# A change to a kernel

A Trainium2 kernel in raw Bass. Each change is traced through the code before it is run; then its result is given, and at the end why.

## The inputs

From the reference program:

~~~python
kernel_name = 'mk_xattn_ffn_d1_seqx_r4_23e59d'
~~~

The reference program's inputs, by name, type and shape:

~~~text
x: float32 [8, 256, 256]
ctx_768: float32 [8, 256, 192]
L0_xattn_Wq: float32 [256, 256]
L0_xattn_Wk: float32 [256, 192]
L0_xattn_Wv: float32 [256, 192]
L0_xattn_Wo: float32 [256, 256]
L0_xattn_bo: float32 [256]
L0_ffn_gw: float32 [256, 32]
L0_ffn_gb: float32 [32]
L0_ffn_w1: float32 [32, 256, 128]
L0_ffn_b1: float32 [32, 128]
L0_ffn_w3: float32 [32, 256, 128]
L0_ffn_b3: float32 [32, 128]
L0_ffn_w2: float32 [32, 128, 256]
L0_ffn_b2: float32 [32, 256]
L0_ffn_sw1: float32 [256, 256]
L0_ffn_sb1: float32 [256]
L0_ffn_sw3: float32 [256, 256]
L0_ffn_sb3: float32 [256]
L0_ffn_sw2: float32 [256, 256]
L0_ffn_sb2: float32 [256]
~~~

## The kernel

This version passes the check below. Parts that the changes do not touch are left out, as marked.

~~~python
from contextlib import ExitStack
import concourse.bass as bass
from concourse import mybir
F32 = mybir.dt.float32
F32R = mybir.dt.float32r
BF16 = mybir.dt.bfloat16
I32 = mybir.dt.int32
U16 = mybir.dt.uint16
U32 = mybir.dt.uint32
ALU = mybir.AluOpType
ACT = mybir.ActivationFunctionType
X = mybir.AxisListType.X
P = 128
BATCHES, LQ, D = 8, 256, 256
DKV = 192
HEADS, HD = 4, 64
TOKENS = BATCHES * LQ
TPB = LQ // P
TILES = TOKENS // P
KD = D // P
KC = DKV // 2
EXPERTS, INTER, TOPK = 32, 128, 4
# ... lines 23 to 26 left out
REGION = P + TOKENS
DISPATCH_ROWS = EXPERTS * REGION
ROW = D + 2 * EXPERTS
UNROLL = 6
HALF_STEP = UNROLL // 2
SLOT_TILES = -(-((TOKENS * TOPK + EXPERTS * (P - 1)) // P) // UNROLL) * UNROLL
LAST = SLOT_TILES // UNROLL - 1
LEAST = -(-(TOKENS * TOPK // P) // UNROLL) - 2
OUT_ROWS = TOKENS
# ... lines 36 to 44 stand in the diff
class Steps:
    def __init__(self, eng, sem):
        self.eng, self.sem, self.base, self.n, self.at = eng, sem, 0, 0, {}
    def body(self, base):
        self.base, self.n, self.at = base, 0, {}
    def did(self, ins, name):
        ins.then_inc(self.sem, 1)
        self.n += 1
        self.at[name] = self.n
    def count(self, name):
        return self.base + self.at[name]
    def need(self, name):
        self.eng.wait_ge(self.sem, self.count(name))
def spread(ap, axis, n):
    ap = ap.unsqueeze(axis)
    shape = list(ap.shape)
    shape[axis] = n
    return ap.to_broadcast(shape)
def product3(pe, y, stationary, moving, start, stop):
    for n, (w, x) in enumerate(((0, 0), (0, 1), (1, 0))):
        ins = pe.matmul(y, stationary[w], moving[x], start=start and n == 0, stop=stop and n == 2)
    return ins
def run_slots(eng, steps, slot, begin=lambda i, final=0: None):
    more, whole = steps
    assert LEAST * UNROLL >= 8
    begin(0)
    for u in range(-2, UNROLL):
        slot(0, u)
    with eng.Fori(1, LAST) as i:
        with eng.If(i < more + LEAST):
            begin(i)
            for u in range(UNROLL):
                slot(i, u)
    begin(more, UNROLL)
# ... lines 79 to 81 left out
    with eng.Else():
        for u in range(UNROLL + 3):
            slot(more, u, UNROLL)
def values(eng, regs, row, last):
    eng.load(regs, row)
    return [eng.snap(r, min_val=0, max_val=last) for r in regs]
def steps_of(eng, steps):
    return [eng.value_load(steps[0:1, n:n + 1], min_val=0, max_val=LAST - LEAST) for n in range(2)]
class TileExperts:
# ... lines 91 to 94 left out
    def move(self, to, of):
        self.eng.reg_mov(self.at[to], self.at[of])
        self.held[to] = self.eng.snap(self.at[to], min_val=0, max_val=WORD_MAX)
    def load(self, to, row):
        self.held[to], = values(self.eng, [self.at[to]], self.words[0:1, bass.ds(row, 1)], WORD_MAX)
# ... lines 100 to 109 left out
    def of(self, u, d):
        n = u + d
        return (self.held[n // UNROLL] >> (16 * (n % UNROLL // 3) + 5 * (n % 3))) & (EXPERTS - 1)
def lies(i, u, d, final):
    return not (isinstance(i, int) and i * UNROLL + u + d < 0) and not (final and u + d >= final)
def ring(i, u, d, final):
    past = LEAST if final else 0
    return i * UNROLL + (past * UNROLL + u + d), (u + d) % UNROLL, i + (past + (u + d) // UNROLL)
def build(nc, a, out):
    with ExitStack() as ctx:
        def sb(name, shape, dt=F32):
            return ctx.enter_context(nc.sbuf_tensor(name, shape, dt))
        places = {}
        def slab(name, size):
            room = sb(name, [P, size])
            places[name] = nc.sbuf_base - 4 * size
            return room
        def within(name, shape, place, first):
            return nc.alloc_sbuf_tensor_at(name, [P, *shape], F32R, offset=places[place] + 4 * first)
        def sem(name):
            return ctx.enter_context(nc.semaphore(name))
        dispatch = nc.dram_tensor("dispatch", [DISPATCH_ROWS + IDLE * P, ROW], F32, kind="Internal").ap()
        shares = nc.dram_tensor("shares", [SHARES + (EXPERTS + IDLE) * P, D], F32, kind="Internal").ap()
        W13 = KD * 2 * INTER
        EC = EXPERTS // BATCHES
# ... lines 135 to 141 stand in the diff
        sw13_low = sb("sw13_low", [P, KD, 2 * SHARED], F32R)
        sw2_high = sb("sw2_high", [P, KS, D], F32R)
        sw2_low = sb("sw2_low", [P, KS, D], F32R)
        sb13 = sb("sb13", [P, 2 * KS])
        b13 = sb("b13", [P, 2, EXPERTS])
        b2 = sb("b2", [EXPERTS + 1, D])
        gw = sb("gw", [P, KD, EXPERTS])
        gb = sb("gb", [P, EXPERTS])
        bo = slab("bo", D)
        bo_parts = sb("bo_parts", [P, D], BF16)
        part_rows = sb("part_rows", [P, P], BF16)
# ... lines 153 to 159 stand in the diff
        earlier = sb("earlier", [P, P], BF16)
        ones = sb("ones", [P, P], BF16)
        lower = sb("lower", [P, GROUPS, GROUPS])
        iota_e = sb("iota_e", [P, EXPERTS])
        region0 = sb("region0", [P, EXPERTS])
        iota_p = sb("iota_p", [P, 1])
        cw = sb("cw", [P, TILES, EXPERTS + 1])
        rstd1 = sb("rstd1", [P, TILES])
        nmr1 = sb("nmr1", [P, TILES])
        mv1 = sb("mv1", [P, TILES, 2])
        st1 = sb("st1", [P, TILES, 6])
        rsq = sb("rsq", [P, 2, TILES])
# ... lines 172 to 186 left out
        xn = part(TPB, D)
# ... lines 188 to 190 left out
        v_sb = part(2, 2, D)
        probs = part(TPB, HEADS, LQ)
        pT = part(TPB, 2, HEADS, P)
        att = part(TPB, D)
# ... lines 195 to 197 left out
        e_w13 = part(UNROLL, W13)
# ... lines 199 to 201 left out
        e_x = shared_in[:, 0:UNROLL * ROW].rearrange("p (r d) -> p r d", r=UNROLL)
        e_y = shared_in[:, UNROLL * ROW:UNROLL * (ROW + D)].rearrange("p (r d) -> p r d", r=UNROLL)
        E_X_CHUNKS = -(-UNROLL * ROW // (KD * LQ))
        work = slab("work", 4 * KD * D + 2 * TPB * ROW + KD * LQ)
# ... lines 206 to 215 left out
        e_meta = work[:, 2048:2048 + UNROLL]
        e_weight, e_index = e_x[:, :, D:D + EXPERTS], e_x[:, :, D + EXPERTS:ROW]
# ... lines 218 to 224 left out
        wk_high, wk_low, wv_high, wv_low = (within(n, [KD, D], "w", late0 + at) for n, at in
                                            (("wk_high", 2048), ("wk_low", 2560), ("wv_high", 3072), ("wv_low", 3584)))
        sw13 = w_slab[:, late0 + 4608:late0 + 5632].rearrange("p (k n) -> p k n", k=KD)
        sw2 = w_slab[:, late0 + 5632:late0 + 6144].rearrange("p (k n) -> p k n", k=KS)
# ... lines 229 to 251 left out
        beats = sb("beats", [P, TPB, GROUPS, GROUPS])
        ties = sb("ties", [P, TPB, GROUPS, GROUPS])
        grank = sb("grank", [P, TPB, GROUPS])
        keep = sb("keep", [P, TPB, GROUPS])
        keep1 = sb("keep1", [P, TPB, GROUPS])
# ... lines 257 to 263 stand in the diff
        base = sb("base", [P, EXPERTS])
        rowof = sb("rowof", [P, TPB, EXPERTS])
        row_now = sb("row_now", [P, TPB, TOPK])
        slot_now = sb("slot_now", [P, 2, TPB * TOPK], U32)
        cnt = nc.alloc_sbuf_tensor_at("cnt", [P, 3, PAD + EXPERTS], F32, offset=places["bo"])
        cnti = nc.alloc_sbuf_tensor_at("cnti", [P, EXPERTS], I32, offset=places["bo"] + 4 * 3 * (PAD + EXPERTS))
        cols = nc.alloc_sbuf_tensor_at("cols", [P, 4], F32, offset=places["bo"] + 4 * (3 * PAD + 4 * EXPERTS))
        table = nc.alloc_sbuf_tensor_at("table", [1, 2, P], I32, offset=places["picked"])
        packed = nc.alloc_sbuf_tensor_at("packed", [1, 2 * BODIES + 2], U16, offset=places["picked"])
# ... lines 273 to 278 stand in the diff
        psF = ctx.enter_context(nc.psum_tensor("psF", [P, 3, 512], F32))
        psG = ctx.enter_context(nc.psum_tensor("psG", [P, 512], F32))
        names = """x0_in x1_in xr_in wk_in wv_in wq_in wo_in gate_in bias_in shared_in w_in
            consts v_steps p_steps padding_ready
            norm1 xn_ready xnT_psum xnT_ready q_psum k_psum v_psum q_ready k_ready v_ready
            scores_psum nmax_ready probs_ready pT_psum pT_ready att_psum att_ready attT_psum
            attT_ready proj_psum bias_split x1_ready xn2_ready xn2T_psum xn2T_ready xn2T_kept
            gate_psum gate_max gate_exp groups_kept masked_ready chosen_ready rank_psum rank_taken slots_ready
            cw_kept steps_ready table_cols table_psum table_ready padding_in
# ... lines 288 to 291 left out
            meta_copied shares_landed y_summed out_done""".split()
        s = {n: sem(n) for n in names}
        scattered = sem("scattered")
        ctx_in = [sem(f"ctx_in{i}") for i in range(2)]
        top_ready = [sem(f"top_ready{j}") for j in range(TPB)]
        stats_ready = [sem(f"stats_ready{j}") for j in range(TPB)]
# ... lines 298 to 305 stand in the diff
        def shared_bank(c, m):
            if c == 0:
                return psS[:, 0, :] if m else psF[:, 0, :]
            return psS[:, 2 * (c % 2) + m, :]
        def hidden_bank(u):
            return psF[:, 0, 0:2 * P] if u % 3 == 2 else psS[:, 2 + u % 3, 0:2 * P]
        def y_bank(u):
            return psG[:, 0:D] if u % 3 == 0 else psF[:, u % 3, 0:D]
        def attT_bank(b):
            return psF[:, 2, :] if isinstance(b, int) and b == BATCHES - 1 else psF[:, 0, :]
        def proj_bank(b, j):
            last = isinstance(b, int) and b == BATCHES - 1
            return psF[:, 1 if j else 2 if last else 0, 0:D]
        block = ctx.enter_context(nc.Block())
        ds = bass.ds
        MID = (2, BATCHES - 2)
        @block.sync
        def _(sp):
            xv = a["x"].rearrange("(t p) d -> p t d", p=P)
            def context(b, par):
                sp.dma_start(ctx_now[0:KC, par], a["ctxT"][:, :, ds(b * LQ, LQ)]).then_inc(ctx_in[par], 16)
# ... lines 327 to 334 left out
            sp.dma_start(bo[:, :], a["bo"].partition_broadcast(P)).then_inc(s["bias_in"], 16)
# ... lines 336 to 343 left out
            def expert_weights(b):
                sp.dma_start(w[:, ds(b * EC, EC), :], a["w"][:, ds(b * EC, EC), :]).then_inc(s["w_in"], 16)
            fronts = dispatch[0:DISPATCH_ROWS].rearrange("(e r) d -> r e d", e=EXPERTS)[0:P]
            def expert_padding(b):
                sp.dma_start(fronts[:, ds(b * EC, EC), :], spread(padding[:, :], 1, EC)).then_inc(s["padding_in"], 16)
            sp.wait_ge(s["padding_ready"], 3)
            idle = dispatch[DISPATCH_ROWS:, :].rearrange("(i p) d -> p i d", p=P)
            sp.dma_start(idle[:, :, 0:D + EXPERTS], spread(padding[:, 0:D + EXPERTS], 1, IDLE)).then_inc(s["padding_in"], 16)
            sp.dma_start(idle[:, :, D + EXPERTS:ROW], idle_index[:, :, :]).then_inc(s["padding_in"], 16)
# ... lines 353 to 363 left out
            row_regs = [sp.alloc_register(f"row{r}") for r in range(UNROLL)]
            def load(i, past=0, first=0, last=UNROLL - 1):
                rows = values(sp, row_regs[first:last + 1], table[0:1, 1, ds(i * UNROLL + (past * UNROLL + first), last + 1 - first)], DISPATCH_ROWS + (IDLE - 1) * P)
                for r in range(first, last + 1):
                    if not isinstance(i, int):
                        sp.wait_ge(s["meta_copied"], i * UNROLL + (past * UNROLL + r - UNROLL + 1))
                    sp.dma_start(e_x[:, r, :], dispatch[ds(rows[r - first], P), :]).then_inc(rows_in[r], 16)
# ... lines 371 to 374 left out
            sp.wait_ge(scattered, 16 * TPB * TOPK * BATCHES)
# ... lines 376 to 378 left out
            sp.wait_ge(s["steps_ready"], 1)
            more, whole = steps_of(sp, steps)
            with sp.Fori(1, LAST) as i:
                with sp.If(i < more + LEAST):
                    load(i)
# ... lines 384 to 395 stand in the diff
                sp.wait_ge(s["y_summed"], g + 1)
                sp.dma_start(ov[:, t:t + n, :], x[:, t:t + n, :]).then_inc(s["out_done"], 16)
                t += n
            sp.wait_ge(s["out_done"], 16 * len(GROUPED))
        @block.gpsimd
        def _(pool):
            st = Steps(pool, s["p_steps"])
            st.did(pool.memset(ident[:, :], 0.0), "ident0")
# ... lines 404 to 406 left out
            pool.affine_select(out=ident[:, :], in_=ident[:, :], compare_op=ALU.not_equal, fill=1.0, base=0,
                               pattern=[[-1, P]], channel_multiplier=1).then_inc(s["consts"], 1)
            st.need("earlier1")
            pool.affine_select(out=earlier[:, :], in_=earlier[:, :], compare_op=ALU.is_gt, fill=0.0, base=0,
                               pattern=[[1, P]], channel_multiplier=-1).then_inc(s["consts"], 1)
            st.need("lower1")
            pool.affine_select(out=lower[:, :, :], in_=lower[:, :, :], compare_op=ALU.is_gt, fill=0.0, base=0,
                               pattern=[[1, GROUPS], [-1, GROUPS]], channel_multiplier=0).then_inc(s["consts"], 1)
            pool.memset(ones[:, :], 1.0).then_inc(s["consts"], 1)
            pool.memset(cw[:, :, EXPERTS:EXPERTS + 1], 1.0).then_inc(s["consts"], 1)
            st.did(pool.memset(packing[:, :], 0.0), "packing")
            for n in range(3):
                st.need("packing")
                st.did(pool.affine_select(out=packing[:, :], in_=packing[:, :], compare_op=ALU.not_equal, fill=float(EXPERTS ** n), base=-n,
                                          pattern=[[-3, 2 * BODIES + 2]], channel_multiplier=1), "packing")
            st.need("packing")
            def count(dst, pattern, base, step):
                return pool.iota(dst, pattern=pattern, base=base, channel_multiplier=step, allow_small_or_imprecise_dtypes=True)
# ... lines 425 to 438 stand in the diff
            pool.wait_ge(s["wkv_rounded"], 1)
            rest(wk_low[0:KC], wk[0:KC], wk_high[0:KC], "wkv_split")
            pool.wait_ge(s["wkv_rounded"], 2)
            rest(wv_low[0:KC], wv[0:KC], wv_high[0:KC], "wkv_split")
# ... lines 443 to 448 left out
            with nc.allow_low_precision("the three parts add up to bo exactly"):
                st.did(pool.tensor_copy(bo_parts[:, :], bo[:, :]), "high part")
                st.need("high part")
                st.did(pool.tensor_tensor(bo[:, :], bo[:, :], bo_parts[:, :], ALU.subtract), "rest")
                st.need("rest")
                st.did(pool.tensor_copy(bo_parts[32:64, :], bo[32:64, :]), "middle part")
                st.need("middle part")
                st.did(pool.tensor_copy(bo_parts[64:, :], bo[64:, :]), "middle part")
                st.need("middle part")
                st.did(pool.tensor_tensor(bo[64:, :], bo[64:, :], bo_parts[64:, :], ALU.subtract), "rest")
                st.need("rest")
                pool.tensor_copy(bo_parts[64:, :], bo[64:, :]).then_inc(s["bias_split"], 1)
# ... lines 461 to 467 left out
            def scatter(b, par, paced=()):
                last, nth, counts = 16 * TPB * TOPK * b, b + 1, [v for _, v in paced]
                if not isinstance(b, int):
                    last, nth, *counts = (pool.snap(pool.to_reg(v), min_val=1) for v in (last, nth, *counts))
# ... lines 472 to 474 left out
                for j in range(TPB):
                    for k in range(TOPK):
                        pair = j * TOPK // 2 + k // 2
                        if paced and pair >= 1 and k % 2 == 0:
                            wait_apart(pool, s[paced[pair - 1][0]], counts[pair - 1])
                        pool.indirect_dma_start(
                            dispatch, bass.IndirectOffsetOnAxis(ap=slot_now[:, par, j * TOPK + k:j * TOPK + k + 1], axis=0),
                            xn2[:, par, j, :], None).then_inc(scattered, 16)
                pool.tensor_copy(cw[:, ds(TPB * b, TPB), 0:EXPERTS], xn2[:, par, :, D:D + EXPERTS]).then_inc(s["cw_kept"], 1)
# ... lines 484 to 507 left out
            def nth_of(i, past=0):
                n = i + (past + 1)
                return n if isinstance(i, int) else pool.snap(pool.to_reg(n), min_val=1)
            def combine(u, nth, i=None, past=0):
                if i is not None:
                    ahead = i * UNROLL + (past * UNROLL + u + 2)
                    wait_apart(pool, s["ey_psum"], ahead if isinstance(i, int) else pool.snap(pool.to_reg(ahead), min_val=1))
                wait_apart(pool, ey_ready[u], nth)
                pool.indirect_dma_start(shares, bass.IndirectOffsetOnAxis(ap=e_number[:, u:u + 1], axis=0), e_y[:, u, :],
                                        None).then_inc(added[u], 16)
            def all_added(tiles):
                for r in range(UNROLL):
                    pool.wait_ge(added[r], more * 16 + 16 * (LEAST + (1 if r < tiles else 0)))
            for u in range(UNROLL):
                combine(u, nth_of(0), 0)
            pool.wait_ge(s["steps_ready"], 1)
            more, whole = steps_of(pool, steps)
            with pool.Fori(1, LAST) as i:
                with pool.If(i < more + LEAST):
                    nth = nth_of(i)
                    for u in range(UNROLL):
# ... lines 529 to 535 left out
            with pool.Else():
                for u in range(HALF_STEP, UNROLL - 1):
                    combine(u, nth, more, LEAST)
                combine(UNROLL - 1, nth)
                all_added(UNROLL)
            pool.memset(landed[:, :], 0.0).then_inc(s["shares_landed"], 1)
        @block.scalar
        def _(act):
            def norm(b):
                if not isinstance(b, int) or b >= 1:
                    act.wait_ge(s["xnT_psum"], b)
                for j in range(TPB):
                    ins = act.activation(xn[:, j, :], x[:, ds(TPB * b + j, 1), :].rearrange("p a d -> p (a d)"), ACT.Identity,
                                         scale=rstd1[:, ds(TPB * b + j, 1)], bias=nmr1[:, ds(TPB * b + j, 1)])
# ... lines 550 to 553 left out
            def q_out(b):
                act.wait_ge(s["q_psum"], b + 1)
                act.activation(qT, psF[:, 2, :].rearrange("p (k n) -> p k n", k=KD), ACT.Copy,
                               scale=float(HD) ** -0.5).then_inc(s["q_ready"], 1)
# ... lines 558 to 616 left out
            def norm2_keep(b):
                act.wait_ge(s["xn2T_ready"], b + 1)
                act.activation(xn2T_all[:, ds(b, 1), :, :].rearrange("p a k n -> p (a k) n"), xn2T, ACT.Copy).then_inc(s["xn2T_kept"], 1)
# ... lines 620 to 658 left out
            for c in range(BATCHES):
# ... lines 660 to 675 left out
                if c == 5:
                    act.wait_ge(s["table_psum"], 1)
                    act.activation(table[0:1, 1, :], psG[0:1, 0:P], ACT.Copy).then_inc(s["table_ready"], 1)
                    act.activation(packed[0:1, :], psG[0:1, P:P + 2 * BODIES + 2], ACT.Copy).then_inc(s["table_ready"], 1)
            tile_experts = TileExperts(act, packed[0:1, :].bitcast(I32), "act_word")
            def experts(i, u, final=0):
                if lies(i, u, 2, final):
                    t, _, _ = ring(i, u, 2, final)
                    act.wait_ge(s["exT_psum"], t + 1)
                    act.activation(e_xT[:, (u + 2) % 3], psS[:, u % 2, 0:D].rearrange("p (k q) -> p k q", k=KD), ACT.Copy).then_inc(s["exT_ready"], 1)
                if lies(i, u, -1, final):
                    t, r, n = ring(i, u, -1, final)
                    if not isinstance(n, int) or n >= 1:
                        act.wait_ge(added[r], n * 16)
# ... lines 690 to 692 left out
                if lies(i, u, 0, final):
                    t, _, _ = ring(i, u, 0, final)
                    act.wait_ge(s["eh_psum"], t + 1)
                    act.activation(e_g[:, u % 3, :], hidden_bank(u)[:, 0:P], ACT.Silu,
                                   bias=b13[:, 0, ds(tile_experts.of(u, 0), 1)]).then_inc(s["eg_ready"], 1)
            act.wait_ge(s["table_ready"], 2)
            act.wait_ge(s["w_in"], 16 * (BATCHES + 1))
            act.wait_ge(s["steps_ready"], 1)
            run_slots(act, steps_of(act, steps), experts, tile_experts.begin)
        @block.tensor
        def _(pe):
            def norm_T(b):
                pe.wait_ge(s["xn_ready"], b + 1)
                for j in range(TPB):
                    for k in range(KD):
                        ins = pe.transpose(psF[:, 2, k * LQ + j * P:k * LQ + (j + 1) * P], xn[:, j, k * P:(k + 1) * P], ident[:, :])
# ... lines 709 to 736 left out
            def proj_v(b, par):
                parts, split = context(b, par)
                for t in range(2):
                    y, rows = psF[:, 0, t * D:(t + 1) * D], slice(t * P, (t + 1) * P)
# ... lines 741 to 755 left out
            def probs_T(b, j):
                pe.wait_ge(s["probs_ready"], TPB * b + (j + 1))
                for t in range(2):
                    for hp in range(HEADS):
                        ins = pe.transpose(psS[:, 2 * j + t, hp * P:(hp + 1) * P], probs[:, j, hp, t * P:(t + 1) * P], ident[:, :])
# ... lines 761 to 774 left out
            def attend_T(b, front):
                for j in range(TPB):
# ... lines 777 to 779 left out
                    for k in range(KD):
                        ins = pe.transpose(attT_bank(b)[:, j * LQ + k * P:j * LQ + (k + 1) * P], att[:, j, k * P:(k + 1) * P], ident[:, :])
# ... lines 782 to 789 left out
            def norm2_T(b, par):
                if not isinstance(b, int) or b >= 1:
                    pe.wait_ge(s["rank_taken"], b + 1)
                for j in range(TPB):
                    pe.wait_ge(s["xn2_ready"], TPB * b + (j + 1))
                    for k in range(KD):
                        ins = pe.transpose(psG[:, k * LQ + j * P:k * LQ + (j + 1) * P], xn2[:, par, j, k * P:(k + 1) * P], ident[:, :])
# ... lines 797 to 804 left out
            def ranks(b):
                pe.wait_ge(s["chosen_ready"], b + 1)
                pe.matmul(psG[:, 0:32], earlier[:, :], chosen[:, 0, :], start=True, stop=True)
                pe.matmul(psG[:, 32:64], earlier[:, :], chosen[:, 1, :], start=True, stop=False)
                pe.matmul(psG[:, 32:64], ones[:, :], chosen[:, 0, :], start=False, stop=True)
# ... lines 810 to 818 stand in the diff
                        pe.wait_ge(s["xn2T_kept"], c + 1)
                    else:
                        pe.wait_ge(s["chunk_split"], c - WHOLE + 1)
                    if c >= 2:
                        pe.wait_ge(s["sh_ready"], KS * (c - 1))
# ... lines 824 to 833 left out
            def shared_down(c, par):
# ... lines 835 to 839 left out
                for j in range(TPB):
                    ins = pe.transpose(psF[0:EXPERTS + 1, 2, j * P:(j + 1) * P], cw_now[:, j, :], ident[:, :])
# ... lines 842 to 850 left out
                for j in range(TPB):
                    y = psF[:, c % 2, j * D:(j + 1) * D]
# ... lines 853 to 862 left out
            def step(b, par, front, front2, tail, tail2):
# ... lines 864 to 879 left out
                if tail:
                    norm2_T(b - 1, 1 - par)
                attend(b, 0, par, front)
                if tail:
# ... lines 884 to 899 left out
            pe.wait_ge(s["consts"], CONSTS - 4)
# ... lines 901 to 920 left out
            for c in range(BATCHES):
# ... lines 922 to 934 left out
                if c == 5:
                    pe.wait_ge(s["table_cols"], 2)
                    pe.matmul(psG[0:1, P:P + 2 * BODIES + 2], cols[:, 0:1], packing[:, :], start=True, stop=True)
                    pe.matmul(psG[0:1, 0:P], cols[:, 1:2], ident[:, :], start=True, stop=True).then_inc(s["table_psum"], 1)
            tile_experts = TileExperts(pe, packed[0:1, :].bitcast(I32), "pe_word")
            def experts(i, u, final=0):
# ... lines 941 to 948 left out
                if lies(i, u, 0, final):
                    t, _, _ = ring(i, u, 0, final)
# ... lines 951 to 960 left out
                if lies(i, u, -2, final):
                    t, _, _ = ring(i, u, -2, final)
                    pe.wait_ge(s["em_ready"], t + 1)
                    if lies(i, u, -5, final):
                        _, r, n = ring(i, u, -5, final)
                        pe.wait_ge(ey_ready[r], n + 1)
                    pe.matmul(y_bank(u + 1), e_mT[:, (u + 1) % 3, :],
                              w[:, ds(tile_experts.of(u, -2), 1), W13:].rearrange("p a n -> p (a n)"), start=True, stop=True).then_inc(s["ey_psum"], 1)
# ... lines 969 to 971 left out
            pe.wait_ge(s["steps_ready"], 1)
            run_slots(pe, steps_of(pe, steps), experts, tile_experts.begin)
        @block.vector
        def _(dve):
            st = Steps(dve, s["v_steps"])
# ... lines 977 to 981 left out
            def rest_of_context(b, par):
                dve.wait_ge(s["ctx_rounded"], b)
                dve.tensor_tensor(ctx_low[0:KC, par], ctx_now[0:KC, par], ctx_high[0:KC, par].bitcast(F32), ALU.subtract).then_inc(s["ctx_split"], 1)
            def rsqrt_var(n, var):
                st.did(dve.tensor_scalar(rsq[:, 0, 0:n], var, EPS, None, ALU.add), "var")
            def rsqrt_half(n):
                st.need("var")
                st.did(dve.tensor_scalar(rsq[:, 1, 0:n].bitcast(I32), rsq[:, 0, 0:n].bitcast(I32), 1, None, ALU.arith_shift_right), "half")
            def rsqrt_guess(n):
                st.need("half")
                y = rsq[:, 1, 0:n].bitcast(I32)
                st.did(dve.tensor_scalar(y, y, -1.0, float(RSQRT_MAGIC), ALU.mult, ALU.add), "root")
            def newton_wy(n, tmp):
                st.need("root")
                st.did(dve.tensor_tensor(tmp, rsq[:, 0, 0:n], rsq[:, 1, 0:n], ALU.mult), "wy")
            def newton_wyy(n, tmp):
                st.need("wy")
                st.did(dve.scalar_tensor_tensor(tmp, tmp, -0.5, rsq[:, 1, 0:n], ALU.mult, ALU.mult), "wyy")
            def newton_root(n, tmp, to=None):
                st.need("wyy")
                y = rsq[:, 1, 0:n]
                st.did(dve.scalar_tensor_tensor(y if to is None else to, tmp, 1.5, y, ALU.add, ALU.mult), "root")
# ... lines 1004 to 1007 left out
            for loaded, t0, t1 in (("x0_in", 0, TPB), ("x1_in", TPB, 2 * TPB), ("xr_in", 2 * TPB, TILES)):
# ... lines 1009 to 1018 left out
                n, tmp = t1 - t0, rstd1[:, t0:t1]
# ... lines 1020 to 1022 left out
                for r in range(3):
                    newton_wy(n, tmp)
                    newton_wyy(n, tmp)
                    newton_root(n, tmp, tmp if r == 2 else None)
                st.need("root")
                dve.scalar_tensor_tensor(nmr1[:, t0:t1], mv1[:, t0:t1, 0], -1.0, rstd1[:, t0:t1], ALU.mult, ALU.mult).then_inc(s["norm1"], 1)
# ... lines 1029 to 1033 left out
            dve.wait_ge(s["consts"], CONSTS - 4)
            dve.wait_ge(s["gate_in"], 32)
            dve.tensor_copy(base[:, :], region0[:, :]).then_inc(s["rank_taken"], 1)
            def by_group(z):
                return z[:, :, :].rearrange("p t (g c) -> p (t g) c", c=GSIZE)
            def gate_logits(b):
                dve.wait_ge(s["gate_psum"], b + 1)
                st.did(dve.tensor_tensor(logit[:, :, :], psG[:, 0:TPB * EXPERTS].rearrange("p (t e) -> p t e", t=TPB),
                                         spread(gb[:, :], 1, TPB), ALU.add), "logit")
                st.need("logit")
                dve.tensor_reduce(gmax[:, :], logit[:, :, :], X, ALU.max, negate=True).then_inc(s["gate_max"], 1)
            def route_groups(b):
# ... lines 1046 to 1048 left out
                st.did(dve.tensor_tensor(score[:, :, :], gexp[:, :, :], spread(gsum[:, :], 2, EXPERTS), ALU.mult), "score")
                st.need("score")
                sv = by_group(score)
                st.did(dve.tensor_tensor(hi2[:, :, :], sv[:, :, 0:2], sv[:, :, 2:4], ALU.max), "hi2")
                st.did(dve.tensor_tensor(lo2[:, :, :], sv[:, :, 0:2], sv[:, :, 2:4], ALU.min), "lo2")
# ... lines 1054 to 1061 left out
                st.did(dve.tensor_tensor(gscore[:, :, :].rearrange("p t g -> p (t g)"), first[:, :], secnd[:, :], ALU.add), "gscore")
            def route_keep(b):
                st.need("gscore")
                other, own = spread(gscore[:, :, :], 2, GROUPS), spread(gscore[:, :, :], 3, GROUPS)
                st.did(dve.tensor_tensor(ties[:, :, :, :], other, own, ALU.is_equal), "equal")
                st.did(dve.tensor_tensor(beats[:, :, :, :], other, own, ALU.is_gt), "beats")
                st.need("equal")
                st.did(dve.tensor_tensor(ties[:, :, :, :].rearrange("p t g h -> p t (g h)"), ties[:, :, :, :].rearrange("p t g h -> p t (g h)"),
                                         spread(lower[:, :, :].rearrange("p g h -> p (g h)"), 1, TPB), ALU.mult), "ties")
                st.need("ties")
                st.did(dve.tensor_tensor(beats[:, :, :, :], beats[:, :, :, :], ties[:, :, :, :], ALU.add), "ahead")
                st.need("ahead")
                st.did(dve.tensor_reduce(grank[:, :, :], beats[:, :, :, :], X, ALU.add), "grank")
                st.need("grank")
                st.did(dve.tensor_scalar(keep[:, :, :], grank[:, :, :], TOPG - 0.5, None, ALU.is_lt), "keep")
                dve.tensor_scalar(keep1[:, :, :], grank[:, :, :], TOPG - 0.5, 1.0, ALU.is_lt, ALU.subtract).then_inc(s["groups_kept"], 1)
            def route_mask(b):
                dve.wait_ge(s["groups_kept"], b + 1)
                st.did(dve.tensor_tensor(by_group(masked), by_group(score), spread(keep[:, :, :].rearrange("p t g -> p (t g)"), 2, GSIZE), ALU.mult), "kept")
            def route_others(b):
                st.need("kept")
                dve.tensor_tensor(by_group(masked), by_group(masked), spread(keep1[:, :, :].rearrange("p t g -> p (t g)"), 2, GSIZE),
                                  ALU.add).then_inc(s["masked_ready"], 1)
            def route_best(b):
                wait_apart(dve, s["masked_ready"], b + 1)
                for j in range(TPB):
                    dve.max(top[:, j, :], masked[:, j, :]).then_inc(top_ready[j], 1)
            def route_index(b):
                for j in range(TPB):
                    wait_apart(dve, top_ready[j], b + 1)
# ... lines 1092 to 1103 stand in the diff
                with nc.allow_low_precision("zeros and ones"):
                    ins = dve.tensor_reduce(chosen[:, :, :], onehot[:, :, :, :].rearrange("p t k e -> p t e k"), X, ALU.add)
                st.did(ins, "chosen")
            def route_weights(par):
                st.need("chosen")
                dve.tensor_tensor(xn2[:, par, :, D:D + EXPERTS], score[:, :, :], chosen[:, :, :], ALU.mult).then_inc(s["chosen_ready"], 1)
            def rank_rows(b):
                dve.wait_ge(s["rank_psum"], b + 1)
                dve.wait_ge(s["rank_taken"], b + 1)
                st.did(dve.tensor_tensor(rowof[:, :, :], psG[:, 0:TPB * EXPERTS].rearrange("p (t e) -> p t e", t=TPB),
                                         spread(base[:, :], 1, TPB), ALU.add), "rowof")
            def rank_base(par):
                st.need("rowof")
                st.did(dve.tensor_tensor(base[:, :], psG[:, 64:64 + EXPERTS], base[:, :], ALU.add), "base")
                dve.tensor_copy(xn2[:, par, :, D + EXPERTS:ROW],
                                psG[:, 128:128 + TPB * EXPERTS].rearrange("p (t e) -> p t e", t=TPB)).then_inc(s["rank_taken"], 1)
            def rank_pick(j):
                st.need("rowof")
                st.did(dve.tensor_tensor(picked[:, j], onehot[:, j], spread(rowof[:, j, :], 1, TOPK), ALU.mult), f"picked{j}")
            def rank_sum():
                st.need(f"picked{TPB - 1}")
                st.did(dve.tensor_reduce(row_now[:, :, :], picked[:, :, :, :], X, ALU.add), "rows")
# ... lines 1126 to 1131 left out
            def attend_take(b, j):
                st.need("prcp")
                dve.wait_ge(s["att_psum"], TPB * b + (j + 1))
                dve.tensor_tensor(att[:, j, :].rearrange("p (h l d) -> p l h d", l=2, d=HD),
                                  psF[:, 2 - j, 0:D].rearrange("p (h l d) -> p l h d", l=2, d=HD),
                                  spread(prcp[:, j, :].rearrange("p (l h) -> p l h", l=2), 3, HD), ALU.mult).then_inc(s["att_ready"], 1)
            def rows_of(b, j):
                return x[:, ds(TPB * b + j, 1), :].rearrange("p a d -> p (a d)")
            def residual(b, j):
                dve.wait_ge(s["proj_psum"], TPB * b + (j + 1))
                dve.tensor_tensor(rows_of(b, j), proj_bank(b, j), rows_of(b, j), ALU.add).then_inc(s["x1_ready"], 1)
            def norm2(b, par, tail):
                n, tmp = TPB, rstd2[:, :]
                nth = b + 1 if isinstance(b, int) else dve.snap(dve.to_reg(b + 1), min_val=1)
                residual(b, 0)
                if tail:
# ... lines 1148 to 1153 left out
                if tail:
# ... lines 1155 to 1159 left out
                if tail:
                    route_best(b - 1)
                st.need("aggr")
                rsqrt_var(n, mv2[:, :, 1])
                if tail:
                    route_index(b - 1)
                rsqrt_half(n)
# ... lines 1167 to 1176 stand in the diff
                newton_wy(n, tmp)
                newton_wyy(n, tmp)
                if tail:
                    route_weights(1 - par)
                newton_root(n, tmp)
                newton_wy(n, tmp)
                newton_wyy(n, tmp)
                newton_root(n, tmp, rstd2[:, :])
                st.need("root")
                if not isinstance(b, int) or b >= 2:
                    dve.wait_ge(scattered, 16 * TPB * TOPK * (b - 1))
                    dve.wait_ge(s["cw_kept"], b - 1)
                for j in range(TPB):
                    dve.tensor_scalar(xn2[:, par, j, 0:D], rows_of(b, j), mv2[:, j, 0:1], rstd2[:, j:j + 1], ALU.subtract,
                                      ALU.mult).then_inc(s["xn2_ready"], 1)
                if tail:
# ... lines 1193 to 1198 left out
            def shared_hidden(c):
                for m in range(KS):
                    dve.wait_ge(s["sh_silu"], KS * c + (m + 1))
                    dve.scalar_tensor_tensor(hs[:, c % 2, m, :], shared_bank(c, m)[:, LQ:2 * LQ], sb13[:, KS + m:KS + m + 1], hs[:, c % 2, m, :],
                                             ALU.add, ALU.mult).then_inc(s["sh_ready"], 1)
            def split_hidden(c):
# ... lines 1205 to 1207 left out
                dve.tensor_tensor(hs_low[c % 2][:, :, :], hs[:, c % 2], hs_high[c % 2][:, :, :].bitcast(F32), ALU.subtract).then_inc(s["hs_split"], 1)
            def shared_add(c):
                dve.wait_ge(s["sh_out_psum"], c + 1)
                xt = x[:, TPB * c:TPB * c + TPB, :]
                dve.tensor_tensor(xt, psF[:, c % 2, :].rearrange("p (t d) -> p t d", t=TPB), xt, ALU.add).then_inc(s["sh_added"], 1)
            def step(b, par, front, front2, tail, tail2):
                if tail:
# ... lines 1215 to 1217 left out
                if tail:
                    gate_logits(b - 1)
                if tail:
                    route_groups(b - 1)
                attend_take(b, 1)
                if tail:
# ... lines 1224 to 1238 left out
            with dve.Fori(0, (MID[1] - MID[0]) // 2) as i:
                for u in range(2):
                    st.body(start + (i * (2 * STEP_COUNT) + u * STEP_COUNT))
                    step(2 * i + (MID[0] + u), u, True, True, True, True)
                    assert st.n == STEP_COUNT, st.n
            st.body(start + (MID[1] - MID[0]) * STEP_COUNT)
# ... lines 1245 to 1254 left out
            shared_hidden(3)
            split_hidden(3)
            route_mask(last)
            route_others(last)
# ... lines 1259 to 1264 stand in the diff
            shared_add(2)
            shared_hidden(4)
            split_hidden(4)
            rank_rows(last)
# ... lines 1269 to 1278 left out
            st.did(dve.scalar_tensor_tensor(cnti[:, :], base[:, :], float(P - 1), region0[:, :], ALU.add, ALU.subtract), "tokens")
            st.need("tokens")
            st.did(dve.tensor_scalar(cnti[:, :], cnti[:, :], P.bit_length() - 1, None, ALU.arith_shift_right), "tiles")
            st.need("tiles")
            st.need("cnt0")
            st.did(dve.tensor_copy(cnt[:, 0, PAD:], cnti[:, :]), "prefix0")
            k, cur, n = 1, 0, 0
            while k < EXPERTS:
                st.need(f"prefix{n}")
                n += 1
                st.did(dve.tensor_tensor(cnt[:, 1 - cur, PAD:], cnt[:, cur, PAD:], cnt[:, cur, PAD - k:PAD + EXPERTS - k], ALU.add), f"prefix{n}")
                k, cur = 2 * k, 1 - cur
            ends, other, expert, idle_row = cnt[:, cur, PAD:], cnt[:, 1 - cur, PAD:], cols[:, 2:3], cols[:, 3:4]
            tile0 = cnt[:, 2, PAD:]
            st.need(f"prefix{n}")
            st.did(dve.tensor_scalar(begun[:, :], iota_e[0:1, 2 * (LEAST + 1):2 * (LAST + 1)], float(HALF_STEP), ends[0:1, EXPERTS - 1:EXPERTS], ALU.mult, ALU.is_lt), "begun")
            st.did(dve.tensor_scalar(other, ends, iota_p[:, 0:1], None, ALU.is_le), "before")
            st.need("begun")
            st.did(dve.tensor_reduce(begun_sums[:, :], begun[:, :].rearrange("p (i h) -> p h i", h=2), X, ALU.add), "begun sums")
            st.did(dve.scalar_tensor_tensor(tile0, ends, -float(P), base[:, :], ALU.mult, ALU.add), "tile0")
# ... lines 1299 to 1306 stand in the diff
            st.did(dve.tensor_scalar(cnt[:, 1 - cur, PAD - 1:PAD], expert, EXPERTS - 0.5, idle_row, ALU.is_gt, ALU.mult), "idle")
            dve.tensor_scalar(cols[:, 0:1], expert, EXPERTS - 1.0, None, ALU.min).then_inc(s["table_cols"], 1)
            st.need("own")
            st.did(dve.tensor_tensor(other, other, tile0, ALU.mult), "tile0 of own")
            st.need("tile0 of own")
            st.need("idle")
            st.did(dve.tensor_reduce(cnt[:, 2, 0:1], cnt[:, 1 - cur, PAD - 1:], X, ALU.add), "begin")
            st.need("begin")
            dve.scalar_tensor_tensor(cols[:, 1:2], iota_p[:, 0:1], float(P), cnt[:, 2, 0:1], ALU.mult, ALU.add).then_inc(s["table_cols"], 1)
# ... lines 1316 to 1320 left out
            tile_experts = TileExperts(dve, packed[0:1, :].bitcast(I32), "dve_word", True)
            def experts(i, u, final=0):
# ... lines 1323 to 1325 left out
                if lies(i, u, -1, final):
                    t, _, _ = ring(i, u, -1, final)
# ... lines 1328 to 1330 left out
                    dve.scalar_tensor_tensor(e_mT[:, (u + 2) % 3, :], hidden_bank(u + 2)[:, P:2 * P], b13[:, 1, ds(tile_experts.of(u, -1), 1)],
                                             e_g[:, (u + 2) % 3, :], ALU.add, ALU.mult).then_inc(s["em_ready"], 1)
                if lies(i, u, 2, final):
                    dve.tensor_copy(e_w13[:, (u + 2) % UNROLL, :], w[:, ds(tile_experts.of(u, 2), 1), 0:W13].rearrange("p a n -> p (a n)")).then_inc(s["ew_ready"], 1)
                if lies(i, u, -3, final):
                    t, r, n = ring(i, u, -3, final)
                    dve.wait_ge(s["ey_psum"], t + 1)
                    dve.wait_ge(s["meta_copied"], t + 1)
                    dve.tensor_scalar(e_y[:, r, :], y_bank(u), e_meta[:, r:r + 1], None,
                                      ALU.mult).then_inc(ey_ready[r], 1)
            dve.wait_ge(s["table_ready"], 2)
# ... lines 1342 to 1357 stand in the diff
def kernel(**inputs):
    import numpy as np
    import concourse.bacc as bacc
    from concourse import mybir as mb
    from concourse.bass_utils import run_bass_kernel_spmd
# ... lines 1363 to 1366 left out
    laid = {
        "x": g["x"].reshape(TOKENS, D),
        "ctxT": _halves(g["ctx_768"].reshape(TOKENS, DKV).T),
        "wq": _halves(t["Wq"].T), "wk": _halves(t["Wk"].T), "wv": _halves(t["Wv"].T), "wo": _halves(t["Wo"].T),
        "bo": t["bo"], "gw": _halves(f["gw"]), "gb": f["gb"],
# ... lines 1372 to 1382 left out
    out = nc.dram_tensor("out", [OUT_ROWS, D], F32, kind="ExternalOutput").ap()
    build(nc, aps, out)
    r = run_bass_kernel_spmd(nc, [{f"in_{n}": v for n, v in laid.items()}], core_ids=[0])
    return r.results[0]["out"][:TOKENS].reshape(_OUT)
~~~

## The check

Each version is built for the chip and then run in the instruction-level simulator with its race detector on. The run must end, and the outputs must be finite and agree with the reference within bounds. A version can fail by a data race, a semaphore race, a deadlock, NaN or inf, wrong values, a read of memory that it has not written, or a refusal by the build. The simulator fills memory that was never written with NaN and refuses most reads of bytes that still belong to an earlier tile.

## Change 1, to the kernel above

~~~diff
--- before.py
+++ after.py
@@ -36,9 +36,12 @@
 SHARES = TOPK * TOKENS
 IDLE = HALF_STEP - 1
 GROUPED = (2, 2, 2, 2, 2, 2, 2, 1, 1)
+HALVES = 2
+HALF = TILES // HALVES
+SIXTH = 10923
 PAD = EXPERTS // 2
 WHOLE = 3
-STEP_COUNT = 41
+STEP_COUNT = 42
 BODIES = SLOT_TILES // UNROLL
 WORD_MAX = 0x7FFF7FFF
 RSQRT_MAGIC = 0x5F3759DF
@@ -135,7 +138,7 @@
         WALL = W13 + D
         w_slab = slab("w", EXPERTS * WALL)
         w = w_slab[:, :].rearrange("p (e n) -> p e n", e=EXPERTS)
-        y_all = w_slab[:, 0:TILES * TOPK * D].rearrange("p (t n) -> p t n", t=TILES)
+        y_all = w_slab[:, 0:TOPK * TILES * D].rearrange("p (k t n) -> p k t n", k=TOPK, t=TILES)
         x = sb("x", [P, TILES, D])
         xn2T_all = sb("xn2T_all", [P, BATCHES, KD, LQ])
         sw13_high = sb("sw13_high", [P, KD, 2 * SHARED], F32R)
@@ -153,7 +156,7 @@
         PARTS = (0, 32, 64)
         ident = sb("ident", [P, P])
         padding = sb("padding", [P, ROW])
-        token4 = sb("token4", [P, TILES])
+        token = sb("token", [P, TILES])
         landed = sb("landed", [1, 1])
         idle_index = sb("idle_index", [P, IDLE, EXPERTS])
         numbered = sb("numbered", [P, TOPK - 1, P], BF16)
@@ -257,7 +260,7 @@
         masked = sb("masked", [P, TPB, EXPERTS])
         top = sb("top", [P, TPB, 8])
         topi = sb("topi", [P, TPB, 8], U32)
-        topf = sb("topf", [P, TPB, TOPK])
+        topf = sb("topf", [P, TPB, 8])
         onehot = sb("onehot", [P, TPB, TOPK, EXPERTS], BF16)
         picked = slab("picked", TPB * TOPK * EXPERTS)[:, :].rearrange("p (t k e) -> p t k e", t=TPB, k=TOPK)
         chosen = sb("chosen", [P, TPB, EXPERTS], BF16)
@@ -273,6 +276,9 @@
         begun = nc.alloc_sbuf_tensor_at("begun", [1, 2 * (LAST - LEAST)], F32, offset=places["bo"] + 4 * (3 * PAD + 4 * EXPERTS) + 32)
         begun_sums = sb("begun_sums", [1, 2])
         steps = sb("steps", [1, 2], I32)
+        share_tiles = nc.alloc_sbuf_tensor_at("share_tiles", [1, TOPK - 1, UNROLL], F32, offset=places["bo"] + 4 * (3 * PAD + 4 * EXPERTS) + 64)
+        sixths = nc.alloc_sbuf_tensor_at("sixths", [1, TOPK - 1, UNROLL], I32, offset=places["bo"] + 4 * (3 * PAD + 4 * EXPERTS) + 160)
+        share_landed = nc.alloc_sbuf_tensor_at("share_landed", [1, (TOPK - 1) * UNROLL], I32, offset=places["picked"] + 256)
         packing = sb("packing", [P, 2 * BODIES + 2])
         e_number = nc.alloc_sbuf_tensor_at("e_number", [P, UNROLL], U32, offset=places["work"] + 4 * (2048 + 8))
         psS = ctx.enter_context(nc.psum_tensor("psS", [P, 4, 512], F32))
@@ -298,8 +304,9 @@
         rows_in = [sem(f"rows_in{r}") for r in range(UNROLL)]
         ey_ready = [sem(f"ey_ready{r}") for r in range(UNROLL)]
         added = [sem(f"added{r}") for r in range(UNROLL)]
+        plane_in = [[sem(f"plane_in{k}_{h}") for h in range(HALVES)] for k in range(TOPK - 1)]
         shares_in = [sem(f"shares_in{g}") for g in range(len(GROUPED))]
-        CONSTS = 16
+        CONSTS = 17
         def wait_apart(eng, semaphore, value):
             eng.wait_ge(s["consts"], 1)
             eng.wait_ge(semaphore, value)
@@ -384,12 +391,19 @@
             load(more, LEAST, 0, HALF_STEP - 1)
             with sp.If(whole >= more):
                 load(more, LEAST, HALF_STEP, UNROLL - 1)
+            sv = shares[0:SHARES, :].rearrange("(k t p) d -> k p t d", p=P, k=TOPK)
+            ov = out.rearrange("(t p) d -> p t d", p=P)
+            sp.wait_ge(s["steps_ready"], 2)
+            for k in range(TOPK - 1):
+                counts = [sp.value_load(share_landed[0:1, n:n + 1], min_val=1, max_val=16 * BODIES) for n in range(k * UNROLL, (k + 1) * UNROLL)]
+                for r in range(UNROLL):
+                    sp.wait_ge(added[r], counts[r])
+                for h in range(HALVES):
+                    sp.dma_start(y_all[:, k, h * HALF:(h + 1) * HALF, :], sv[k][:, h * HALF:(h + 1) * HALF, :]).then_inc(plane_in[k][h], 16)
             sp.wait_ge(s["shares_landed"], 1)
-            sv = shares[0:SHARES, :].rearrange("(t p k) d -> p t (k d)", p=P, k=TOPK)
-            ov = out.rearrange("(t p) d -> p t d", p=P)
             t = 0
             for g, n in enumerate(GROUPED):
-                sp.dma_start(y_all[:, t:t + n, :], sv[:, t:t + n, :]).then_inc(shares_in[g], 16)
+                sp.dma_start(y_all[:, TOPK - 1, t:t + n, :], sv[TOPK - 1][:, t:t + n, :]).then_inc(shares_in[g], 16)
                 t += n
             t = 0
             for g, n in enumerate(GROUPED):
@@ -425,14 +439,15 @@
             count(iota_e[:, :], [[1, EXPERTS]], 0, 0).then_inc(s["consts"], 1)
             count(region0[:, :], [[REGION, EXPERTS]], P, 0).then_inc(s["consts"], 1)
             count(iota_p[:, :], [[0, 1]], 0, 1).then_inc(s["consts"], 1)
-            count(token4[:, :], [[TOPK * P, TILES]], 0, TOPK).then_inc(s["consts"], 1)
+            count(token[:, :], [[P, TILES]], 0, 1).then_inc(s["consts"], 1)
+            pool.memset(topf[:, :, TOPK:], -1.0).then_inc(s["consts"], 1)
             pool.memset(padding[:, 0:D + EXPERTS], 0.0).then_inc(s["padding_ready"], 1)
             count(padding[:, D + EXPERTS:ROW], [[P, EXPERTS]], SHARES, 1).then_inc(s["padding_ready"], 1)
             count(idle_index[:, :, :], [[P, IDLE], [0, EXPERTS]], SHARES + EXPERTS * P, 1).then_inc(s["padding_ready"], 1)
             st.did(pool.memset(numbered[:, :, :], 0.0), "numbered0")
             st.need("numbered0")
-            for k in range(1, TOPK):
-                pool.affine_select(out=numbered[:, k - 1, :], in_=numbered[:, k - 1, :], compare_op=ALU.not_equal, fill=float(k), base=0,
+            for k in range(TOPK - 1):
+                pool.affine_select(out=numbered[:, k, :], in_=numbered[:, k, :], compare_op=ALU.not_equal, fill=float((TOPK - 1 - k) * TOKENS), base=0,
                                    pattern=[[-1, P]], channel_multiplier=1).then_inc(s["consts"], 1)
             def rest(low, whole, high, done):
                 pool.tensor_tensor(low, whole, high.bitcast(F32), ALU.subtract).then_inc(s[done], 1)
@@ -810,9 +825,9 @@
                 pe.matmul(psG[:, 64:96], ones[:, :], chosen[:, 0, :], start=True, stop=False)
                 pe.matmul(psG[:, 64:96], ones[:, :], chosen[:, 1, :], start=False, stop=True)
                 index = psG[:, 128:128 + TPB * EXPERTS]
-                for k in range(1, TOPK):
-                    pe.matmul(index, numbered[:, k - 1, :], onehot[:, :, k, :], start=(k == 1), stop=False)
-                pe.matmul(index, ident[:, :], spread(token4[:, ds(TPB * b, TPB)], 2, EXPERTS), start=False, stop=True).then_inc(s["rank_psum"], 1)
+                for k in range(TOPK - 1):
+                    pe.matmul(index, numbered[:, k, :], onehot[:, :, k, :], start=(k == 0), stop=False)
+                pe.matmul(index, ident[:, :], spread(token[:, ds(TPB * b, TPB)], 2, EXPERTS), start=False, stop=True).then_inc(s["rank_psum"], 1)
             def shared_up(c, m):
                 if m == 0:
                     if c < WHOLE:
@@ -1092,12 +1107,16 @@
                     st.did(dve.max_index(topi[:, j, :], top[:, j, :], masked[:, j, :]), f"topi{j}")
             def route_number():
                 st.need(f"topi{TPB - 1}")
-                st.did(dve.tensor_copy(topf[:, :, :], topi[:, :, 0:TOPK]), "topf")
+                st.did(dve.tensor_copy(topf[:, :, 0:TOPK], topi[:, :, 0:TOPK]), "topf")
+            def route_sort():
+                for j in range(TPB):
+                    ins = dve.max(top[:, j, :], topf[:, j, :])
+                st.did(ins, "sorted")
             def route_onehot():
-                st.need("topf")
+                st.need("sorted")
                 with nc.allow_low_precision("zeros and ones"):
-                    ins = dve.tensor_tensor(onehot[:, :, :, :].rearrange("p t k e -> p (t k) e"), spread(iota_e[:, :], 1, TPB * TOPK),
-                                            spread(topf[:, :, :].rearrange("p t k -> p (t k)"), 2, EXPERTS), ALU.is_equal)
+                    ins = dve.tensor_tensor(onehot[:, :, :, :], spread(spread(iota_e[:, :], 1, TOPK), 1, TPB),
+                                            spread(top[:, :, 0:TOPK], 3, EXPERTS), ALU.is_equal)
                 st.did(ins, "onehot")
             def route_chosen():
                 st.need("onehot")
@@ -1167,10 +1186,14 @@
                 if tail:
                     route_number()
                 rsqrt_guess(n)
+                if tail:
+                    st.need("topf")
                 newton_wy(n, tmp)
                 if tail:
+                    route_sort()
+                newton_wyy(n, tmp)
+                if tail:
                     route_onehot()
-                newton_wyy(n, tmp)
                 newton_root(n, tmp)
                 if tail:
                     route_chosen()
@@ -1259,6 +1282,8 @@
             route_best(last)
             route_index(last)
             route_number()
+            st.need("topf")
+            route_sort()
             route_onehot()
             route_chosen()
             route_weights(1)
@@ -1299,8 +1324,13 @@
             st.did(dve.tensor_scalar(idle_row, ends[:, EXPERTS - 1:EXPERTS], -float(P), float(DISPATCH_ROWS), ALU.mult, ALU.add), "idle row")
             st.need("before")
             st.did(dve.tensor_reduce(expert, other, X, ALU.add), "expert")
+            st.did(dve.tensor_tensor(share_tiles[:, :, :], spread(ends[0:1, EXPERTS - TOPK:EXPERTS - 1], 2, UNROLL), spread(iota_e[0:1, 0:UNROLL], 1, TOPK - 1), ALU.subtract), "share tiles")
             st.need("begun sums")
             dve.tensor_copy(steps[:, :], begun_sums[:, :]).then_inc(s["steps_ready"], 1)
+            st.need("share tiles")
+            st.did(dve.tensor_scalar(sixths[:, :, :], share_tiles[:, :, :], float(UNROLL - 1), float(SIXTH), ALU.add, ALU.mult), "sixths")
+            st.need("sixths")
+            dve.tensor_scalar(share_landed[:, :].rearrange("p (k r) -> p k r", k=TOPK - 1), sixths[:, :, :], 16, 4, ALU.arith_shift_right, ALU.logical_shift_left).then_inc(s["steps_ready"], 1)
             st.need("expert")
             st.did(dve.tensor_scalar(other, iota_e[:, :], expert, None, ALU.is_equal), "own")
             st.need("idle row")
@@ -1342,16 +1372,20 @@
             dve.wait_ge(s["w_in"], 16 * (BATCHES + 1))
             dve.wait_ge(s["steps_ready"], 1)
             run_slots(dve, steps_of(dve, steps), experts, tile_experts.begin)
+            for k in range(TOPK - 1):
+                for h in range(HALVES):
+                    xt = x[:, h * HALF:(h + 1) * HALF, :]
+                    dve.wait_ge(plane_in[k][h], 16)
+                    if k:
+                        st.need(f"plane{k - 1} {h}")
+                    st.did(dve.tensor_tensor(xt, y_all[:, k, h * HALF:(h + 1) * HALF, :], xt, ALU.add), f"plane{k} {h}")
+            st.need(f"plane{TOPK - 2} {HALVES - 1}")
             t = 0
             for g, n in enumerate(GROUPED):
-                y, xt = y_all[:, t:t + n, :], x[:, t:t + n, :]
+                xt = x[:, t:t + n, :]
+                dve.wait_ge(shares_in[g], 16)
+                dve.tensor_tensor(xt, y_all[:, TOPK - 1, t:t + n, :], xt, ALU.add).then_inc(s["y_summed"], 1)
                 t += n
-                dve.wait_ge(shares_in[g], 16)
-                st.did(dve.tensor_tensor(y[:, :, 0:2 * D], y[:, :, 0:2 * D], y[:, :, 2 * D:4 * D], ALU.add), f"pairs{g}")
-                st.need(f"pairs{g}")
-                st.did(dve.tensor_tensor(y[:, :, 0:D], y[:, :, 0:D], y[:, :, D:2 * D], ALU.add), f"sums{g}")
-                st.need(f"sums{g}")
-                dve.tensor_tensor(xt, y[:, :, 0:D], xt, ALU.add).then_inc(s["y_summed"], 1)
 _OUT = (BATCHES, LQ, D)
 def _halves(w):
     return w.reshape(2, w.shape[0] // 2, -1).transpose(1, 0, 2)
~~~

### Trace

1. Hunks in order.
- Constants: HALVES, HALF=8, SIXTH; STEP_COUNT 41→42.
- `y_all` becomes k-major over the same 16384 floats of `w_slab`.
- `token4` becomes `token`.
- `topf` becomes 8 wide.
- New fixed-address `share_tiles`, `sixths` (in `bo`) and `share_landed` (in `picked`).
- New `plane_in[3][2]`; CONSTS 17.
- SP: plane loads gated by `added` counts, with `steps_ready` at 2. The last plane goes by groups.
- Pool: token iota, -1 memset, new `numbered` fills.
- PE: index matmuls use k=0..2.
- DVE: `route_sort`, a new one-hot, the share-count arithmetic, plane adds.

2. Constants: does the count of `consts` still work? Printed increments: ident, earlier, lower, ones, cw make 5; iota_e, region0, iota_p, token make 9; the topf memset makes 10; three `numbered` selects make 13. 17-4=13, which DVE and PE wait for, so the -1 fill and `numbered` precede their first use. Old: 12=16-4, consistent.

3. STEP_COUNT: `route_sort` issues two `dve.max` but one `st.did`. One more step gives 42. `st.need("topf")` adds none.

4. Sorting. `topf[:, j, :]` holds four distinct indices and four -1.0. `dve.max` gives eight values in descending order, so `top[:, j, 0:4]` is the chosen experts, highest first. The write to `top` follows `max_index`, whose completion `route_number` waited for through `topi1`; `topf` is waited for before `newton_wy`. `route_onehot` needs "sorted", the second max; the first is ahead of it in the strict FIFO. Operands of the one-hot are [P,2,4,32] with three free dims, the same rank as the `beats` compare. iota gives steps 0,0,1; top gives 8,1,0. Legal.

5. Share index. Fills are (3-k)*2048: 6144, 4096, 2048, all exact in BF16; k=3 adds 0. The index is plane*2048+token, with plane 3 for the highest expert. `sv` is "(k t p)", which matches. Padding rows still start at SHARES.

6. Is a plane complete when it is read? Plane 0 holds the lowest of four experts, at most 28; plane 1 at most 29; plane 2 at most 30. `ends[28:31]` is the inclusive tile prefix. For slot r the number of tiles is floor((E-r+5)/6). With E=60, r=0: 65*10923=709995, >>16 is 10, <<4 is 160. With r=5: 60*10923=655380, >>16 is 10, also right. The products stay below 2^24, so fp32 is exact. `added[r]` reaches 16 per tile. ScalarE waits `added[r]` at n*16 before slot r goes round, so one DMA per semaphore is in flight and a full count means landed.

7. Does a plane load overwrite live weights? WALL=768. Plane 0 covers floats 0..4095 (experts 0 to 5), plane 1 up to expert 10, plane 2 up to 12287, exactly expert 15. When `ends[28]` tiles have landed, every matmul and `e_w13` copy of experts 0..28 is past, along added, ey_ready, ey_psum. Remaining tiles read experts 29..31 from float 22272. Plane 3 waits for `shares_landed`. No overlap.

8. Waits in SP: all row loads are issued before the new waits, so they cannot hold up the tiles they wait for. `steps_ready` reaches 2 from the same DVE queue. `plane_in` gets 16 once each. Plane adds on x: `plane{k-1} {h}` is waited for before each read-modify-write, and plane2 half 1 before the groups; half 0 of plane 2 is earlier in the FIFO.

9. Addresses in `picked`: SLOT_TILES = ceil(95/6)*6 = 96, BODIES=16, so `packed` takes 68 bytes. `share_landed` takes 256..327; `table[0,1]` starts at 512. No overlap with live data. The last readers of `picked` before this write are partly in lines left out.

10. Addresses in `bo` (1024 bytes): 4*(48+128)=704. `cols` is 704..719. `begun` starts at 736. LAST=15, LEAST = ceil(64/6)-2 = 9, so `begun` is 2*6=12 floats, 48 bytes: 736..783. `share_tiles` starts at 704+64=768 and takes 72 bytes: 768..839. `sixths` is 864..935, within the slab. So `share_tiles` shares bytes 768..783, on partition 0, with the last four elements of `begun`.

11. Is that overlap ordered? The DVE order is: before; `st.need("begun")`; "begun sums", which reads all 12 elements of `begun`; tile0; idle row; `st.need("before")`; expert; "share tiles", which writes 768..839; only then `st.need("begun sums")`. The count for "before" is lower than that of "begun sums", so the last wait ahead of the write does not cover the read. The step waits between are therefore no ordering: a write lands on bytes whose reader has no awaited completion.

12. Does queue order alone settle it? Values would come out right if the reader starts first, as FIFO start order suggests. The Trainium skill's VectorE page warns that the drain is no data-visibility fence and that same-engine dependences take a semaphore; it measures read-after-write, and does not state write-after-read. The kernel's own `rank_base` puts `st.need("rowof")` before rewriting `base`, whose earlier reader is "rowof"; that wait guards just such a write after a read. An unawaited pair of this kind is what a race detector would report.

13. Rest: shifts 16 and 4 are both bit operations on int32; `sixths` is written before it, with a wait. 18 value loads need SP registers; the register limit is not stated, so that stays open.

14. Weighing: routing, counts, weight reuse and semaphores hold. The one fault is `share_tiles` over the tail of `begun` before `st.need("begun sums")`, met on every schedule if same-queue write-after-read counts as unordered; otherwise the version would pass, since the values are unaffected. The forecast leans to a data race, with a pass as the close alternative.

Verdict before the run: it fails with a data race (chance of passing: 43 in 100).

### Result

The version failed with a data race.

~~~text
RaceCondition: Single-core race (core 0)
WRITE(share_tiles_71) without proper synchronization with prior op READ(begun_70) which is DVE instruction #613, but this WRITE is only synchronized with DVE instructions through #612.
Prior Instruction I-5263 : DVE TensorReduce wait:S[v_steps]>=417 out=[dt.float32@begun_sums_set:[[2, 1], [1, 2]]] in=[dt.float32@begun_70_set:[[12, 1], [1, 2], [2, 6]]] op=AluOpType.add axis=AxisListType.X  update:S[v_steps]++1
Current Instruction I-5268 : DVE TensorTensor out=[dt.float32@share_tiles_71_set:[[18, 1], [1, 18]]] in=[dt.float32@cnt_65_set+92:[[144, 1], [1, 3], [0, 6]], dt.float32@iota_e_set:[[32, 1], [0, 3], [1, 6]]] op=AluOpType.subtract  update:S[v_steps]++1
~~~

## Trying a fix

Steps 10 and 11 found this. The message's READ(begun_70), DVE #613, is the "begun sums" reduce; WRITE(share_tiles_71) is ordered only through #612. `share_tiles`, at `+ 64`, covers begun's last four floats. The repair gives both temporaries bytes past begun.

~~~diff
--- before.py
+++ after.py
@@ -277,6 +277,6 @@
         begun_sums = sb("begun_sums", [1, 2])
         steps = sb("steps", [1, 2], I32)
-        share_tiles = nc.alloc_sbuf_tensor_at("share_tiles", [1, TOPK - 1, UNROLL], F32, offset=places["bo"] + 4 * (3 * PAD + 4 * EXPERTS) + 64)
-        sixths = nc.alloc_sbuf_tensor_at("sixths", [1, TOPK - 1, UNROLL], I32, offset=places["bo"] + 4 * (3 * PAD + 4 * EXPERTS) + 160)
+        share_tiles = nc.alloc_sbuf_tensor_at("share_tiles", [1, TOPK - 1, UNROLL], F32, offset=places["bo"] + 4 * (3 * PAD + 4 * EXPERTS) + 96)
+        sixths = nc.alloc_sbuf_tensor_at("sixths", [1, TOPK - 1, UNROLL], I32, offset=places["bo"] + 4 * (3 * PAD + 4 * EXPERTS) + 192)
         share_landed = nc.alloc_sbuf_tensor_at("share_landed", [1, (TOPK - 1) * UNROLL], I32, offset=places["picked"] + 256)
         packing = sb("packing", [P, 2 * BODIES + 2])
~~~

`begun` ends at byte 784 of the slab; `share_tiles` now takes 800 to 871 and `sixths` 896 to 967, both inside 1024 and apart from each other. No instruction or count changes. The remaining risk lies behind the first fault: the early plane loads read `shares` and overwrite part of `w` while later tiles still run, and the check has not yet reached them. The traced ordering there looks sound, so a pass is likelier. Chance of passing: 79 in 100.

The patched version passed the check.

The pass confirms that, with `share_tiles` off the bytes of `begun`, the check finds no further race; the patched version was not run on a chip. The patch cures the fault, adds no wait and keeps the whole change, giving up nothing. `sixths` already lay past `begun`; it moves because `share_tiles` at 800 to 871 would reach its old start at 864. No run tested either offset alone.

## Why change 1 failed

The deciding rule comes from the message: a DVE write over bytes that an earlier DVE instruction read needs a wait or an explicit drain covering that read. Queue position does not count. Before the change no printed line wrote on the bytes of `begun` after its sum was taken, so no such wait was needed.

Whether a chip would be harmed is unclear: DVE is a strict FIFO and other DVE work lies between the two, and no run on a chip is shown.

The trace in hindsight. The forecast was right, by a narrow margin. Steps 10 and 11 decided it, and they hold.

Step 12's doubt, whether the checker accepts queue order for a write after a read on DVE, is settled: it does not. The pass of the patched version settles for the simulator the doubts left in steps 9 and 13: the earlier readers of `picked` and the registers for 18 value loads. Step 9 rested partly on left-out readers.

To carry over. When a change places new tensors at hand-computed offsets in a shared slab, add up each neighbour's byte range with its real shape, and where two meet, check that a wait before the new write covers the neighbour's last use, read or write, on the same engine too.
